# A change to a kernel

A Trainium2 kernel in raw Bass. Each change is traced through the code before it is run; then its result is given, and at the end why.

## The inputs

The reference program's inputs, by name, type and shape:

~~~text
x: float32 [2, 2048, 512]
ctx_1024: float32 [2, 128, 512]
mask_Bx1x1xS2_ik0: int32 [2, 1, 1, 128]
mask_1x1xSxS2_ik0: int32 [1, 1, 2048, 128]
g_xattn: float32 [1]
g_ffn: float32 [1]
L0_xattn_Wq: float32 [512, 512]
L0_xattn_bq: float32 [512]
L0_xattn_Wk: float32 [512, 512]
L0_xattn_bk: float32 [512]
L0_xattn_Wv: float32 [512, 512]
L0_xattn_bv: float32 [512]
L0_ffn_router: float32 [512, 8]
L0_ffn_experts_gate: float32 [8, 512, 256]
L0_ffn_experts_up: float32 [8, 512, 256]
L0_ffn_experts_down: float32 [8, 256, 512]
L0_ffn_shared_gate: float32 [512, 512]
L0_ffn_shared_up: float32 [512, 512]
L0_ffn_shared_down: float32 [512, 512]
~~~

## The kernel

This version passes the check below. Parts that the changes do not touch are left out, as marked.

~~~python
from contextlib import ExitStack
import concourse.bass as bass
import numpy as np
from concourse import mybir
F32, F16 = mybir.dt.float32, mybir.dt.float16
I32, U32 = mybir.dt.int32, mybir.dt.uint32
ALU = mybir.AluOpType
ACT = mybir.ActivationFunctionType
AX = mybir.AxisListType
P = 128
B, S, E = 2, 2048, 512
T = 128
H, D = 16, 32
NX, DX, DS, TOP = 8, 256, 512, 2
TOK = B * S
NT = TOK // P
EC = E // P
HG = H // EC
# ... lines 19 to 24 stand in the diff
X_SCALE = 1024.0
W_TOP = 16384.0
H_TOP = 16384.0
TINY = 2.0 ** -100
SMALL = 2.0 ** -40
LO_UP = 2048.0
EXPONENT = 0x7F800000
def build(nc, x, ctx_t, pad, sub, gates, wq_t, wk_t, wv_t, bq, bk, bv, router, w_gu, w_down, s_gu, s_down, out):
    x_tiles = x.rearrange("b (j p) d -> (b j) p d", p=P)
    out_tiles = out.rearrange("b (j p) d -> (b j) p d", p=P)
    sub_tiles = sub.rearrange("a b (j p) t -> (a b j) p t", p=P)
    HALF = NT // B
# ... lines 37 to 43 stand in the diff
            return ctx.enter_context(nc.sbuf_tensor(name, shape, dt))
        def sems(names):
            return [ctx.enter_context(nc.semaphore(n)) for n in names.split()]
        bank = [ctx.enter_context(nc.psum_tensor(f"bank{i}", [P, 512], F32)) for i in range(8)]
        SPREAD_COLS = 24
        CH = 2048
        XD = DX // P * E
        SD = DS // P * E
        EXPERT_CHUNKS, DOWN_CHUNKS = NX * EC * 2 * DX // CH, NX * XD // CH
        SHARED_AT = (EXPERT_CHUNKS + 1) * 2 * CH
        SDOWN_AT = SHARED_AT + 4 * CH
        weights = sb("weights", [P, (SDOWN_AT + 3 * SD) // 2])
        gu = weights[:, :].bitcast(F16)
        def slot(i):
            return weights[:, i * CH:(i + 1) * CH]
        def raw(i):
            return weights[:, bass.ds((i + 1) * CH, CH)]
        def halves(i):
            return [gu[:, bass.ds((2 * i + k) * CH, CH)] for k in range(2)]
        def shared_halves(i):
            return [gu[:, SHARED_AT + (2 * i + k) * CH:SHARED_AT + (2 * i + k + 1) * CH] for k in range(2)]
        swd = gu[:, SDOWN_AT:SDOWN_AT + 3 * SD].rearrange("p (a n) -> p a n", a=3)
        wq_raw, sd_raw = slot(EXPERT_CHUNKS), slot(2)
        ident = sb("ident", [P, P])
        ident16 = sb("ident16", [P, P], F16)
        before = sb("before", [P, P], F16)
        ones = sb("ones", [P, P], F16)
        pad_raw = sb("pad_raw", [P, B, T], I32)
        pad_bias = sb("pad_bias", [P, B, T])
        pad_keep = sb("pad_keep", [P, B, T])
        gate_raw = sb("gate_raw", [P, 2])
        gate = sb("gate", [P, 2])
        bq_s = sb("bq_s", [P, EC])
        bk_s = sb("bk_s", [P, EC])
        router_s = sb("router_s", [P, EC, NX])
        router_w = sb("router_w", [P, 2, EC, NX], F16)
        half_power = sb("half_power", [P, 1])
        peak = sb("peak", [P, P])
        peak_all = sb("peak_all", [P, SPREAD_COLS])
        peak_top = sb("peak_top", [P, 1])
        peak_diag = sb("peak_diag", [P, P])
        ones_f = sb("ones_f", [P, P])
        w_scale = sb("w_scale", [P, 6])
        w_back = sb("w_back", [P, 6])
        h_scale = sb("h_scale", [P, 1])
        half_back = sb("half_back", [P, 1])
        f_back = sb("f_back", [P, 1])
        expert_no = sb("expert_no", [P, NX])
        region_at = sb("region_at", [P, NX])
        token_no = sb("token_no", [P, HALF, B], I32)
        step_at = sb("step_at", [P, NT])
        upto_e = sb("upto_e", [P, NX, NX])
        slot_no = sb("slot_no", [P, SLOTS])
        zeros_i = sb("zeros_i", [P, LISTS // P], I32)
        seen = sb("seen", [P, NX], F16)
        prob_all = sb("prob_all", [P, NT * TOP])
        row_list = sb("row_list", [P, NT * TOP])
        row_all = sb("row_all", [P, NT * TOP], U32)
        slot_row = sb("slot_row", [P, SLOTS], I32)
        slot_expert = sb("slot_expert", [P, SLOTS], I32)
        ARENA = 23 * 1024
        arena = sb("arena", [P, ARENA])
        top = [0]
        def carve(cols):
            top[0] += cols
            assert top[0] <= ARENA, top[0]
            return arena[:, top[0] - cols:top[0]]
        wq = carve(EC * E).bitcast(F16).rearrange("p (a n) -> p a n", a=2)
        k_t = carve(B * EC * T).rearrange("p (c b t) -> p c b t", b=B, c=EC)
        vaug = carve(B * H * (D + 1)).rearrange("p (b h d) -> p b h d", b=B, h=H)
        score = [carve(H * T) for _ in range(2)]
        wk_s = score[0].rearrange("p (c n) -> p c n", c=EC)
        wv_s = score[1].rearrange("p (c n) -> p c n", c=EC)
        probs_t = [carve(HG * T) for _ in range(2)]
        x_in = [carve(E) for _ in range(2)]
        DOWN_END = (DOWN_CHUNKS + 1) * CH
        assert top[0] >= DOWN_END
        xn = [carve(E) for _ in range(2)]
        x_res = [carve(E) for _ in range(2)]
        x_halves = carve(E).bitcast(F16)
        x_hi, x_lo = x_halves[:, 0:E], x_halves[:, E:2 * E]
        q_t = [carve(E) for _ in range(2)]
        attn = carve(E)
        x1 = [carve(E) for _ in range(2)]
        xn2 = [carve(E) for _ in range(2)]
        MIXED_END = top[0]
        bv_s = attn
        ctx_s = arena[:, MIXED_END - 2 * E:MIXED_END].rearrange("p (c n) -> p c n", c=EC)
        x2t = [carve(E).bitcast(F16) for _ in range(2)]
        s_x1, s_t, s_base = carve(E), carve(DS), carve(E)
        s_h_hi, s_h_lo = carve(DS // 2).bitcast(F16), carve(DS // 2).bitcast(F16)
        sub_raw = carve(T).bitcast(I32)
        sub_bias = carve(T)
        mask_bias = [carve(T) for _ in range(2)]
        peaks_of = [carve(H) for _ in range(2)]
        peaks_neg = carve(HG)
        stats = [carve(6) for _ in range(2)]
        stats2 = [carve(6) for _ in range(2)]
        mv, mv2 = [carve(2) for _ in range(2)], [carve(2) for _ in range(2)]
        norm, norm2 = [carve(3) for _ in range(2)], [carve(3) for _ in range(2)]
        inv_sum = carve(H)
        logit_top, logit_neg = carve(1), carve(1)
        r_exp, r_sum, r_inv, r_prob, r_top = carve(NX), carve(1), carve(1), carve(NX), carve(NX)
        r_idx = carve(NX).bitcast(U32)
        r_idxf = carve(TOP)
        first = [carve(NX) for _ in range(2)]
        second = [carve(NX) for _ in range(2)]
        chosen = [carve(NX // 2).bitcast(F16) for _ in range(2)]
        at_row = carve(NX)
        junk = [carve(NX) for _ in range(2)]
        row_f = carve(TOP)
        LAST_LISTS = 8
        row_i = [carve(TOP).bitcast(U32) for _ in range(2 + LAST_LISTS)]
        tok_i = [carve(1).bitcast(I32) for _ in range(2 + LAST_LISTS)]
        reached = carve(NX * NT)
        n_tiles, upto, ahead = carve(NX), carve(NX), carve(NX)
        below = carve(NX * NX)
        passed = carve(SLOTS * NX)
        passed_n = carve(SLOTS * NX)
        expert_f, row_sf = carve(SLOTS), carve(SLOTS)
        later = carve(NT * TOP * (NX - 1))
        row_slots = carve(NT * TOP)
        top[0] = 0
        down = carve(DOWN_END).bitcast(F16)
        def by_expert(w):
            return w.rearrange("p (x n) -> p x n", n=XD)
        def down_raw(i):
            if i in (0, 3):
                return slot(EXPERT_CHUNKS)
            at = {1: DOWN_CHUNKS, 2: DOWN_CHUNKS - 1}[i] * CH
            return arena[:, at:at + CH]
        def down_halves(i):
            by_half = down[:, 2 * i * CH:2 * (i + 1) * CH].rearrange("p (x a n) -> p x a n", a=2, n=XD)
            return by_half[:, :, 0], by_half[:, :, 1]
        id_in = [carve(1).bitcast(I32) for _ in range(4)]
        xg = [carve(E) for _ in range(4)]
        g_hi = [carve(E // 2).bitcast(F16) for _ in range(2)]
        g_lo = [carve(E // 2).bitcast(F16) for _ in range(2)]
        g_act = [carve(DX) for _ in range(2)]
        g_h = [carve(DX) for _ in range(2)]
        g_h_hi = [carve(DX // 2).bitcast(F16) for _ in range(2)]
        g_h_lo = [carve(DX // 2).bitcast(F16) for _ in range(2)]
        g_top = carve(1)
        g_size = [carve(1) for _ in range(4)]
        g_scale = [carve(1) for _ in range(2)]
        g_ht = carve(DX).bitcast(F16)
        g_y = [carve(E) for _ in range(2)]
        assert top[0] <= MIXED_END
        top[0] = MIXED_END
        f_x = [carve(E).bitcast(F16) for _ in range(2)]
        f_x1 = [[carve(E) for _ in range(B)] for _ in range(2)]
        f_idx = [carve(B * TOP).bitcast(U32) for _ in range(2)]
        f_act = [carve(DS) for _ in range(2)]
        f_h = [carve(DS) for _ in range(2)]
        f_h_hi = [carve(DS // 2).bitcast(F16) for _ in range(2)]
        f_h_lo = [carve(DS // 2).bitcast(F16) for _ in range(2)]
        def row_at(i):
            return weights[:, i * E:(i + 1) * E]
        f_y = [[[row_at(4 * u + 2 * b + k) for k in range(TOP)] for b in range(B)] for u in range(2)]
        f_out = [[row_at(8 + 2 * u + b) for b in range(B)] for u in range(2)]
        small_in, kv_in, v_in, wq_in = sems("small_in kv_in v_in wq_in")
        shared_in, sdown_in, down_peak_in = sems("shared_in0 shared_in1"), *sems("sdown_in down_peak_in")
        expert_in, down_in = sems("expert_in0 expert_in1 expert_in2"), sems("down_in0 down_in1 down_in2 down_in3")
        x_here, res_here, xn2_out, x1_out, rows_out = (
            sems(f"{n}0 {n}1") for n in ("x_here", "res_here", "xn2_out", "x1_out", "rows_out"))
        x2t_out, s_x1_here, s_base_out, sp_passed = sems("x2t_out s_x1_here s_base_out sp_passed")
        sub_here, list_zero = sems("sub_here list_zero")
        id_here, xg_here = (sems(f"{n}0 {n}1 {n}2 {n}3") for n in ("id_here", "xg_here"))
        y_out = sems("y_out0 y_out1")
        f_x_here, f_x1_here, f_y_here, f_out_done = (sems(f"{n}0 {n}1") for n in ("f_x_here", "f_x1_here", "f_y_here", "f_out_done"))
        dve_passed, pool_passed, peak_step, peak_read = sems("dve_passed pool_passed peak_step peak_read")
        const_set, pool_set, peak_set, peak_moved, diag_ready, scale_set, prep_hi, prep_lo, kv_mm, kv_set, gate_set, router_hi, router_lo = sems(
            "const_set pool_set peak_set peak_moved diag_ready scale_set prep_hi prep_lo kv_mm kv_set gate_set router_hi router_lo")
        ln1_stats, ln1_mv, ln1_eps, ln1_std, ln1_norm, xn_ready = sems("ln1_stats ln1_mv ln1_eps ln1_std ln1_norm xn_ready")
        xt_done, hi_ready, lo_ready, q_done, q_ready = sems("xt_done hi_ready lo_ready q_done q_ready")
        sub_set, mask_half, mask_set = sems("sub_set mask_half mask_set")
        s_done, max_done, shift_done, exp_done, pt_done, pt_ready, av_done, neg_done = sems(
            "s_done max_done shift_done exp_done pt_done pt_ready av_done neg_done")
        inv_done, attn_done = sems("inv_done0 inv_done1"), sems("attn_done0 attn_done1")
        x1_ready, ln2_stats, ln2_mv, ln2_eps, ln2_std, xn2_ready = sems(
            "x1_ready ln2_stats ln2_mv ln2_eps ln2_std xn2_ready")
        x2t_done, x2t_hi_ready, x2t_ready, logits_done, logit_max, logit_shift, r_exp_done, r_inv_done, r_top_done = sems(
            "x2t_done x2t_hi_ready x2t_ready logits_done logit_max logit_shift r_exp_done r_inv_done r_top_done")
        r_idx_done, first_done, chosen_done, rank_done, at_row_done, row_f_done, row_ready, tok_ready, seen_done, seen_zero = sems(
            "r_idx_done first_done chosen_done rank_done at_row_done row_f_done row_ready tok_ready seen_done seen_zero")
# ... lines 229 to 237 left out
        def live(n, total):
            return not isinstance(n, int) or 0 <= n < total
        def need(eng, sem, value):
            if not isinstance(value, int) or value > 0:
                eng.wait_ge(sem, value)
        def hold(eng, passed_by, *waits):
            for sem, value in waits:
                need(eng, sem, value)
            if not all(isinstance(value, int) for _, value in waits):
# ... lines 247 to 292 left out
        def list_at(n, u):
            return 2 + n - (NT - LAST_LISTS) if isinstance(n, int) and n >= NT - LAST_LISTS else u
# ... lines 295 to 307 left out
        def _(sp):
# ... lines 309 to 314 left out
            def body(J, v):
                n, j, u = tile(J, v, LX1 + 1)
                if live(n, NT):
                    sp.wait_ge(x1_ready, n + 1)
                    sp.dma_start(x1_dram[bass.ds(j * P + u * S, P), :], x1[u]).then_inc(x1_out[u], 16)
                n, j, u = tile(J, v, LX2 + 1)
                if live(n, NT):
                    sp.wait_ge(xn2_ready, n + 1)
                    sp.dma_start(xn_dram[bass.ds(j * P + u * S, P), :], xn2[u]).then_inc(xn2_out[u], 16)
                    if u == 0:
                        sp.wait_ge(x2t_ready, n + 1)
                        sp.dma_start(xt_dram[bass.ds(j, 1)].rearrange("a p d -> (a p) d"), x2t[u]).then_inc(x2t_out, 16)
                n, j, u = tile(J, v, 0)
                if live(n, NT):
                    need(sp, xn_ready, n - 1)
                    sp.dma_start(x_in[u], x_tiles[bass.ds(j + u * HALF, 1)].rearrange("a p d -> (a p) d")).then_inc(x_here[u], 16)
                    if u == 0:
                        need(sp, sub_set, j)
                        sp.dma_start(sub_raw, sub_tiles[bass.ds(j, 1)].rearrange("a p d -> (a p) d")).then_inc(sub_here, 16)
                n, j, u = tile(J, v, LX1 - 1)
                if live(n, NT):
                    need(sp, x1_ready, n - 1)
                    sp.dma_start(x_res[u], x_tiles[bass.ds(j + u * HALF, 1)].rearrange("a p d -> (a p) d")).then_inc(res_here[u], 16)
                n, j, u = tile(J, v, LB)
                if live(n, NT) and u == 1:
                    store_base(j)
                n, j, u = tile(J, v, LD - 1)
                if live(n, NT) and u == 1:
                    fetch_x1(j)
            def store_base(j):
                hold(sp, sp_passed, (s_base_done, j + 1))
                sp.dma_start(x1_dram[bass.ds(j * P + S, P), :], s_base).then_inc(s_base_out, 16)
            def fetch_x1(j):
                hold(sp, sp_passed, (x1_out[1], 16 * (j + 1)))
                hold(sp, sp_passed, (s_base_done, j))
                sp.dma_start(s_x1, x1_dram[bass.ds(j * P + S, P), :]).then_inc(s_x1_here, 16)
            def load_down(i):
                sp.dma_start(down_raw(i), down_src(i)).then_inc(down_in[i], 16)
            def beside(it):
                if it == 1:
                    sp.dma_start(wv_s, wv_t).then_inc(v_in, 16)
                if it == NT:
                    sp.wait_ge(prep_lo, EXPERT_LO + EXPERT_CHUNKS)
                    load_down(0)
            def store_x1(n):
                sp.wait_ge(x1_ready, n + 1)
                sp.dma_start(x1_dram[n // 2 * P + n % 2 * S:n // 2 * P + n % 2 * S + P, :], x1[n % 2]).then_inc(x1_out[n % 2], 16)
            def store_xn(n):
                sp.wait_ge(xn2_ready, n + 1)
                sp.dma_start(xn_dram[n // 2 * P + n % 2 * S:n // 2 * P + n % 2 * S + P, :], xn2[n % 2]).then_inc(xn2_out[n % 2], 16)
            pipeline(sp, body, NT, LAST, beside=beside, head=HEAD1)
            store_x1(N30)
            store_xn(N29)
            sp.wait_ge(av_done, EC * NT)
            load_down(1)
            load_down(2)
            sp.wait_ge(prep_lo, DOWN_LO + 1)
            load_down(3)
            store_xn(N30)
            store_x1(N31)
            sp.wait_ge(x2t_ready, N30 + 1)
            sp.dma_start(xt_dram[N30 // 2:N30 // 2 + 1].rearrange("a p d -> (a p) d"), x2t[0]).then_inc(x2t_out, 16)
            store_xn(N31)
            store_base(J27)
            fetch_x1(J29)
            sp.wait_ge(x2t_out, 16 * HALF)
            for u in range(2):
                sp.wait_ge(x1_out[u], 16 * HALF)
                sp.wait_ge(xn2_out[u], 16 * HALF)
                sp.wait_ge(rows_out[u], 16 * TOP * HALF)
            sp.wait_ge(plan_ready, 1)
            sp.drain().then_inc(pass1_over, 1)
            sp.wait_ge(pass1_over, 5)
            def body2(J, v):
                s, j, u = tile(J, v, 0, 4, SPAN2)
# ... lines 390 to 396 stand in the diff
                    sp.wait_ge(fu_done, FIRST + n - 1)
                    sp.dma_start(f_x[u], xt_dram[bass.ds(n, 1)].rearrange("a p d -> (a p) d")).then_inc(f_x_here[u], 16)
                n, j, u = tile(J, v, 1)
                if live(n, HALF):
                    need(sp, f_out_ready, B * (n - 1))
                    for b in range(B):
                        sp.dma_start(f_x1[u][b], x1_dram[bass.ds(n * P + b * S, P), :]).then_inc(f_x1_here[u], 16)
            def beside2(it):
                if it == 3:
                    store_base(J29)
                    fetch_x1(J31)
                if it == 7:
                    store_base(J31)
                if it == SLOTS:
                    sp.wait_ge(s_base_out, 16 * HALF)
                if it >= SLOTS:
                    body3((it - SLOTS) // 2, (it - SLOTS) % 2)
            pipeline(sp, body2, SLOTS, LAG2, SPAN2, beside=beside2)
            pipeline(sp, body3, HALF, LAG3, start=LAG2)
        @block.gpsimd
        def _(pool):
            g = nc.gpsimd
            g.memset(ident[:, :], 0.0).then_inc(pool_set, 1)
            g.memset(ones[:, :], 1.0).then_inc(pool_set, 1)
            g.memset(half_power[:, :], -0.5).then_inc(pool_set, 1)
            g.memset(zeros_i[:, :], 0).then_inc(pool_set, 1)
            g.memset(seen[:, :], 0.0).then_inc(seen_zero, 1)
# ... lines 424 to 430 stand in the diff
                            pattern=[[1, P]], channel_multiplier=-1).then_inc(const_set, 1)
            g.iota(expert_no[:, :], [[1, NX]], base=0, channel_multiplier=0, allow_small_or_imprecise_dtypes=True).then_inc(const_set, 1)
            g.iota(region_at[:, :], [[REGION, NX]], base=0, channel_multiplier=0, allow_small_or_imprecise_dtypes=True).then_inc(const_set, 1)
            g.iota(token_no[:, :, :], [[P, HALF], [S, B]], base=0, channel_multiplier=1).then_inc(const_set, 1)
            g.iota(step_at[:, :], [[P, NT]], base=0, channel_multiplier=0, allow_small_or_imprecise_dtypes=True).then_inc(const_set, 1)
            g.iota(slot_no[:, :], [[1, SLOTS]], base=0, channel_multiplier=0, allow_small_or_imprecise_dtypes=True).then_inc(const_set, 1)
            g.iota(upto_e[:, :, :], [[1, NX], [-1, NX]], base=0, channel_multiplier=0, allow_small_or_imprecise_dtypes=True).then_inc(const_set, 1)
            pool.wait_ge(small_in, 96)
            pool.wait_ge(const_set, 8)
            g.tensor_scalar(upto_e[:, :, :], upto_e[:, :, :], 0.0, None, ALU.is_ge).then_inc(const_set, 1)
            g.tensor_scalar(pad_bias[:, :, :], pad_raw[:, :, :], 0.0, MASKED, ALU.is_equal, ALU.mult).then_inc(const_set, 1)
# ... lines 442 to 456 stand in the diff
                g.tensor_scalar(norm2[u][:, 0:1], mv2[u][:, 1:2], EPS, None, ALU.add).then_inc(ln2_eps, 1)
                pool.wait_ge(ln2_eps, n + 1)
                g.tensor_tensor(norm2[u][:, 1:2], norm2[u][:, 0:1], half_power[:, :], ALU.pow).then_inc(ln2_std, 1)
            def body(J, v):
                def shift(k):
                    n, j, u = tile(J, v, LS)
                    if live(n, NT):
                        pool.wait_ge(max_done, group(n, k))
                        sc = score[u].rearrange("p (h t) -> p h t", h=H)[:, k * HG:(k + 1) * HG, :]
                        mx = peaks_of[u][:, k * HG:(k + 1) * HG].unsqueeze(2).to_broadcast([P, HG, T])
                        g.tensor_tensor(sc, sc, mx, ALU.subtract).then_inc(shift_done, 1)
                shift(0)
                n, j, u = tile(J, v, LS - 1)
                if live(n, NT):
                    if u == 0:
                        hold(pool, pool_passed, (sub_here, 16 * (j + 1)))
                        g.tensor_scalar(sub_bias, sub_raw, 0.0, MASKED, ALU.is_equal, ALU.mult).then_inc(sub_set, 1)
                    pool.wait_ge(sub_set, j + 1)
                    need(pool, max_done, group(n - 2, EC - 1))
                    g.tensor_tensor(mask_bias[u], sub_bias, pad_keep[:, u, :], ALU.mult).then_inc(mask_half, 1)
                shift(1)
                if live(n, NT):
                    pool.wait_ge(mask_half, n + 1)
                    g.tensor_tensor(mask_bias[u], mask_bias[u], pad_bias[:, u, :], ALU.add).then_inc(mask_set, 1)
                shift(2)
                n, j, u = tile(J, v, LX1)
                if live(n, NT):
                    second_norm(n, u)
                n, j, u = tile(J, v, 0)
                if live(n, NT):
                    hold(pool, pool_passed, (ln1_mv, n + 1))
                    g.tensor_scalar(norm[u][:, 0:1], mv[u][:, 1:2], EPS, None, ALU.add).then_inc(ln1_eps, 1)
                    pool.wait_ge(ln1_eps, n + 1)
                    g.tensor_tensor(norm[u][:, 1:2], norm[u][:, 0:1], half_power[:, :], ALU.pow).then_inc(ln1_std, 1)
                    hold(pool, pool_passed, (ln1_std, n + 1))
                    g.tensor_scalar(norm[u][:, 2:3], mv[u][:, 0:1], norm[u][:, 1:2], -1.0, ALU.mult, ALU.mult).then_inc(ln1_norm, 1)
                n, j, u = tile(J, v, LK)
                if live(n, NT):
                    rows_of(n, j, u)
            pipeline(pool, body, NT, LAST, head=HEAD1)
            second_norm(N31, 1)
            for n in (N28, N29, N30, N31):
                rows_of(n, n // 2, n % 2)
            g.drain().then_inc(pass1_over, 1)
            pool.wait_ge(pass1_over, 5)
            def body2(J, v):
                s, j, u = tile(J, v, 0, 4, SPAN2)
                if live(s, SLOTS):
                    hold(pool, pool_passed, (gt_done, s - 3), (id_here[u], 16 * (j + 1)))
                    g.indirect_dma_start(xg[u], None, xn_dram, bass.IndirectOffsetOnAxis(ap=id_in[u], axis=0)).then_inc(xg_here[u], 16)
            def body3(J, v):
                n, j, u = tile(J, v, 1)
                if live(n, HALF):
                    need(pool, f_y_here[u], 16 * B * TOP * j)
                    g.tensor_copy(f_idx[u], row_all[:, bass.ds(n * (B * TOP), B * TOP)]).then_inc(f_idx_ready, 1)
                    hold(pool, pool_passed, (f_idx_ready, n + 1), (f_out_ready, B * (n - 1)))
                    for b in range(B):
                        for k in range(TOP):
                            at = b * TOP + k
                            g.indirect_dma_start(f_y[u][b][k], None, y_dram,
                                                 bass.IndirectOffsetOnAxis(ap=f_idx[u][:, at:at + 1], axis=0)).then_inc(f_y_here[u], 16)
            def beside2(it):
                if it == SLOTS + 1:
                    for u in range(2):
                        pool.wait_ge(y_out[u], 16 * ((SLOTS + 1 - u) // 2))
                if it >= SLOTS:
                    body3((it - SLOTS) // 2, (it - SLOTS) % 2)
            pipeline(pool, body2, SLOTS, LAG2, SPAN2, beside=beside2)
            pipeline(pool, body3, HALF, LAG3, start=LAG2)
        @block.scalar
        def _(act):
# ... lines 528 to 536 left out
            def body(J, v):
# ... lines 538 to 552 left out
                    need(act, fd_done, j)
                    a.activation(s_h_hi, s_t, ACT.Copy, scale=1.0 / LO_UP).then_inc(f_h_hi_done, 1)
                take_probs(0)
                if isinstance(J, int) and SPAN1 * J + v == NT + LV - 1:
                    act.wait_ge(q_done, NT)
                    down_high(0)
                n, j, u = tile(J, v, 1)
                if live(n, NT):
                    act.wait_ge(ln1_norm, n + 1)
                    need(act, xt_done, n - 1)
                    a.activation(xn[u], x_in[u], ACT.Identity, scale=norm[u][:, 1:2], bias=norm[u][:, 2:3]).then_inc(xn_ready, 1)
                take_probs(1)
                n, j, u = tile(J, v, LQ)
                if live(n, NT):
                    act.wait_ge(xt_done, n + 1)
                    need(act, q_done, n)
                    a.activation(x_hi, bank[0][:, :], ACT.Copy, scale=X_SCALE).then_inc(hi_ready, 1)
                exponent(0)
                n, j, u = tile(J, v, LR)
                if live(n, NT):
                    act.wait_ge(logit_shift, n + 1)
                    need(act, r_idx_done, n)
                    a.activation(r_exp, bank[1][:, 0:NX], ACT.Exp, scale=w_back[:, 4:5], bias=logit_neg, accum_out=r_sum).then_inc(r_exp_done, 1)
                if isinstance(J, int):
                    midway(SPAN1 * J + v)
                elif v == 0:
                    split_high(J)
                exponent(1)
                take_probs(2)
                n, j, u = tile(J, v, LX2)
                if live(n, NT):
                    act.wait_ge(x2t_done, n + 1)
                    need(act, logits_done, n - 1)
                    if u == 0:
                        need(act, x2t_out, 16 * j)
                    else:
                        need(act, fu_done, j)
                    a.activation(x2t[u][:, 0:E], bank[1][:, :], ACT.Copy, scale=X_SCALE).then_inc(x2t_hi_ready, 1)
                take_probs(3)
                n, j, u = tile(J, v, LG)
                if live(n, NT) and u == 1:
                    act.wait_ge(fu_done, j + 1)
                    need(act, f_h_lo_done, j)
                    a.activation(s_t, bank[G_BANK][:, :], ACT.Tanh, scale=half_back[:, :]).then_inc(f_act_ready, 1)
                exponent(2)
                n, j, u = tile(J, v, LS)
                if live(n, NT):
                    act.wait_ge(neg_done, n + 1)
                    for h in range(H - HG, H):
                        sc = score[u][:, h * T:(h + 1) * T]
                        last = a.activation(sc, sc, ACT.Exp, bias=peaks_neg[:, h - H + HG:h - H + HG + 1])
                    last.then_inc(exp_done, 1)
                n, j, u = tile(J, v, LQ)
                if live(n, NT):
                    act.wait_ge(q_done, n + 1)
                    need(act, s_done, group(n - 2, EC - 1))
                    for c in range(EC):
                        last = a.activation(q_t[u][:, c * P:(c + 1) * P], bank[0][:, c * P:(c + 1) * P], ACT.Identity,
                                            scale=w_back[:, 0:1], bias=bq_s[:, c:c + 1])
                    last.then_inc(q_ready, 1)
            def load_expert(i):
                act.dma_start(raw(i), expert_src(i)).then_inc(expert_in[expert_group(i)], 16)
            def beside(it):
                if it == 0:
                    for i in range(2):
                        act.dma_start(slot(i), shared_src(i)).then_inc(shared_in[i], 16)
                    act.dma_start(sd_raw, s_down_flat).then_inc(sdown_in, 16)
# ... lines 620 to 625 stand in the diff
                        load_expert(i)
                if it == SHARED_IT + 2:
                    act.wait_ge(scale_set, 3)
                    a.activation(shared_halves(0)[0], slot(0), ACT.Copy, scale=w_scale[:, 5:6]).then_inc(prep_hi, 1)
                if it == 7:
                    act.wait_ge(peak_step, 3 + DOWN_CHUNKS)
                    for i in range(2, 6):
                        load_expert(i)
                if it == 9:
                    act.wait_ge(prep_lo, SDOWN_LO + 1)
                    for i in range(2):
                        load_expert(i)
                if it == SPREAD_IT:
                    act.wait_ge(scale_set, 6)
            def midway(it):
                if it == SHARED_IT + 3:
                    a.activation(shared_halves(1)[0], slot(1), ACT.Copy, scale=w_scale[:, 5:6]).then_inc(prep_hi, 1)
                if it == SHARED_IT + 4:
                    act.wait_ge(scale_set, 4)
                    a.activation(swd[:, 0, :], sd_raw, ACT.Copy, scale=w_scale[:, 3:4]).then_inc(prep_hi, 1)
                if it == SHARED_IT + 5:
                    act.wait_ge(prep_hi, SDOWN_HI + 1)
                    a.activation(swd[:, 2, :], swd[:, 0, :], ACT.Copy, scale=1.0 / LO_UP).then_inc(prep_hi, 1)
            def down_high(i):
                act.wait_ge(prep_lo, DOWN_LO + (3 if i == 3 else 0))
                act.wait_ge(down_in[i], 16)
                a.activation(down_halves(i)[0], by_expert(down_raw(i)), ACT.Copy, scale=w_scale[:, 2:3]).then_inc(prep_hi, 1)
            def split_high(J):
                i = J - SPLIT_J
                act.wait_ge(prep_lo, EXPERT_LO + i)
                a.activation(halves(i)[0], raw(i), ACT.Copy, scale=w_scale[:, 1:2]).then_inc(prep_hi, 1)
            def router_exp(n):
                act.wait_ge(logit_shift, n + 1)
                act.wait_ge(r_idx_done, n)
                a.activation(r_exp, bank[LOGIT_BANK[n]][:, 0:NX], ACT.Exp, scale=w_back[:, 4:5], bias=logit_neg, accum_out=r_sum).then_inc(r_exp_done, 1)
            def shared_tanh(j):
                act.wait_ge(fu_done, j + 1)
                act.wait_ge(f_h_lo_done, j)
                a.activation(s_t, bank[GATE_BANK[j]][:, :], ACT.Tanh, scale=half_back[:, :]).then_inc(f_act_ready, 1)
            def shared_high(j):
                act.wait_ge(f_h_ready, j + 1)
                act.wait_ge(fd_done, j)
                a.activation(s_h_hi, s_t, ACT.Copy, scale=1.0 / LO_UP).then_inc(f_h_hi_done, 1)
            pipeline(act, body, NT, LAST, beside=beside, head=HEAD1)
            router_exp(N29)
            shared_high(J27)
            act.wait_ge(x2t_done, N30 + 1)
            act.wait_ge(logits_done, N29)
            act.wait_ge(x2t_out, 16 * (HALF - 1))
            a.activation(x2t[0][:, 0:E], bank[TURN_BANK[N30]][:, :], ACT.Copy, scale=X_SCALE).then_inc(x2t_hi_ready, 1)
            act.wait_ge(x2t_done, N31 + 1)
            act.wait_ge(q_done, NT)
            a.activation(x_hi, bank[TURN_BANK[N31]][:, :], ACT.Copy, scale=X_SCALE).then_inc(x2t_hi_ready, 1)
            router_exp(N30)
            router_exp(N31)
            a.drain().then_inc(pass1_over, 1)
            act.wait_ge(av_done, EC * NT)
            down_high(1)
            shared_tanh(J29)
            down_high(2)
            shared_high(J29)
            shared_tanh(J31)
            act.wait_ge(pass1_over, 5)
            def body2(J, v):
                s, j, u = tile(J, v, 3, 2, SPAN2)
                if live(s, SLOTS):
                    act.wait_ge(g_ht_done, s + 1)
# ... lines 693 to 695 left out
                if live(s, SLOTS):
                    act.wait_ge(g_y_ready, s + 1)
                    act.dma_start(y_dram[bass.ds(s * P, P), :], g_y[u]).then_inc(y_out[u], 16)
# ... lines 699 to 713 left out
            def body3(J, v):
# ... lines 715 to 720 left out
                if live(n, HALF):
                    for b in (1, 0):
                        act.wait_ge(f_out_ready, B * n + 2 - b)
                        act.dma_start(out_tiles[bass.ds(n + b * HALF, 1)].rearrange("a p d -> (a p) d"), f_out[u][b]).then_inc(f_out_done[u], 16)
# ... lines 725 to 741 left out
        def _(dve):
            d = nc.vector
            dve.wait_ge(pool_set, 6)
# ... lines 745 to 760 left out
            def scale_of(i, col, least=TINY):
# ... lines 762 to 764 left out
                bits = w_back[:, i:i + 1].bitcast(I32)
# ... lines 766 to 800 left out
            def body(J, v):
# ... lines 802 to 811 left out
                def normalise(half, lag):
                    n, j, u = tile(J, v, lag)
                    if live(n, NT):
# ... lines 815 to 819 left out
                        d.tensor_tensor(attn[:, half * hs * D:(half + 1) * hs * D].rearrange("p (h d) -> p h d", h=hs), av[:, :, 0:D],
                                        inv.unsqueeze(2).to_broadcast([P, hs, D]), ALU.mult).then_inc(attn_done[half], 1)
# ... lines 822 to 860 left out
                if isinstance(J, int) and SPAN1 * J + v == NT + LV - 1:
                    down_low(0)
                normalise(0, LV)
                if isinstance(J, int):
# ... lines 865 to 891 left out
                if live(n7, NT):
# ... lines 893 to 896 left out
                    d.tensor_scalar(prob_all[:, bass.ds(n7 * TOP, TOP)], r_top[:, 0:TOP], r_inv, gate[:, 1:2], ALU.mult, ALU.mult)
                    dve.wait_ge(first_done, n7 + 1)
                    d.tensor_tensor(chosen[u7], first[u7], second[u7], ALU.add).then_inc(chosen_done, 1)
                if live(n8, NT):
                    at = list_at(n8, u8)
                    dve.wait_ge(row_f_done, n8 + 1)
                    if at == u8:
                        need(dve, rows_out[u8], 16 * TOP * j8)
                    d.tensor_copy(row_i[at], row_f).then_inc(row_ready, 1)
                    d.tensor_copy(row_list[:, bass.ds(n8 * TOP, TOP)], row_f)
# ... lines 907 to 910 left out
                if isinstance(J, int) and SPAN1 * J + v == EXPERT_IT + 1:
                    top_peaks(3)
                if isinstance(J, int) and SPAN1 * J + v == EXPERT_IT + 2:
# ... lines 914 to 928 left out
            def shared_base(j, at=G_BANK):
# ... lines 930 to 932 left out
                d.scalar_tensor_tensor(s_base, bank[at][:, :], f_back[:, :], s_x1, ALU.mult, ALU.add).then_inc(s_base_done, 1)
# ... lines 934 to 1005 left out
            def plan():
# ... lines 1007 to 1009 left out
                link(d.tensor_tensor(r3, bank[0][:, 0:NX].unsqueeze(2).to_broadcast([P, NX, NT]),
                                     step_at[:, :].unsqueeze(1).to_broadcast([P, NX, NT]), ALU.is_gt))
                link(d.tensor_reduce(n_tiles, r3, AX.X, ALU.add))
                d.tensor_scalar(ahead, n_tiles, -float(P), float(REGION), ALU.mult, ALU.add)
                link(d.tensor_tensor(le, upto_e[:, :, :], n_tiles.unsqueeze(1).to_broadcast([P, NX, NX]), ALU.mult))
# ... lines 1015 to 1017 left out
                link(d.tensor_tensor(p3, slot_no[:, :].unsqueeze(2).to_broadcast([P, SLOTS, NX]),
                                     upto.unsqueeze(1).to_broadcast([P, SLOTS, NX]), ALU.is_ge))
                link(d.tensor_tensor(pn, p3, ahead.unsqueeze(1).to_broadcast([P, SLOTS, NX]), ALU.mult))
# ... lines 1021 to 1026 left out
            def rows_to_slots():
                l3 = later.rearrange("p (r e) -> p r e", e=NX - 1)
                link(d.tensor_tensor(l3, row_list[:, :].unsqueeze(2).to_broadcast([P, NT * TOP, NX - 1]),
                                     region_at[:, 1:NX].unsqueeze(1).to_broadcast([P, NT * TOP, NX - 1]), ALU.is_ge))
                link(d.tensor_tensor(l3, l3, ahead[:, 0:NX - 1].unsqueeze(1).to_broadcast([P, NT * TOP, NX - 1]), ALU.mult))
# ... lines 1032 to 1046 left out
            def rows_listed(n):
# ... lines 1048 to 1052 left out
                d.tensor_copy(row_i[list_at(n, u)], row_f).then_inc(row_ready, 1)
# ... lines 1054 to 1082 left out
            def last_rows():
# ... lines 1084 to 1089 left out
                d.tensor_tensor(attn[:, hs * D:2 * hs * D].rearrange("p (h d) -> p h d", h=hs), av[:, :, 0:D],
                                inv.unsqueeze(2).to_broadcast([P, hs, D]), ALU.mult).then_inc(attn_done[1], 1)
# ... lines 1092 to 1163 left out
            def body3(J, v):
# ... lines 1165 to 1169 left out
                if live(n, HALF):
                    def prob(b, k):
                        return prob_all[:, bass.ds(n * (B * TOP) + (b * TOP + k), 1)]
# ... lines 1173 to 1206 left out
        def _(pe):
# ... lines 1208 to 1228 left out
            pe.wait_ge(pool_set, 6)
# ... lines 1230 to 1244 left out
            def it_is_first(n, k):
                return isinstance(n, int) and n == 0 and k == 0
            def shared(c, part, half, dc):
                at = (2 * c + part) * DS + dc * P
                return gu[:, bass.ds(SHARED_AT + (2 * (at // CH) + half) * CH + at % CH, P)]
            def shared_product(dst, x, part, dcs):
                for dc in dcs:
                    for c in range(EC):
                        x_hi_c, x_lo_c = x[:, c * P:(c + 1) * P], x[:, E + c * P:E + (c + 1) * P]
                        at = dst[:, dc * P:(dc + 1) * P]
                        t.matmul(at, shared(c, part, 0, dc), x_hi_c, start=(c == 0), stop=False)
                        t.matmul(at, shared(c, part, 0, dc), x_lo_c, start=False, stop=False)
                        last = t.matmul(at, shared(c, part, 1, dc), x_hi_c, start=False, stop=(c == EC - 1))
# ... lines 1258 to 1266 left out
            def body(J, v):
# ... lines 1268 to 1287 left out
                def mix_values(k):
                    n, j, u = tile(J, v, LV)
                    if live(n, NT):
# ... lines 1291 to 1297 left out
                        for h in range(HG):
                            at = (k % 2 * HG + h) * (D + 1)
                            last = t.matmul(bank[A_BANK][:, at:at + D + 1], probs_t[k % 2][:, h * P:(h + 1) * P],
                                            vaug[:, u, k * HG + h, :], start=True, stop=True)
                        last.then_inc(av_done, 1)
                def queries(chunks):
                    n, j, u = tile(J, v, LQ)
                    if live(n, NT):
# ... lines 1306 to 1308 left out
                        for co in chunks:
                            dst = bank[0][:, co * P:(co + 1) * P]
                            for ci in range(EC):
                                at = ci * E + co * P
                                xs = slice(ci * P, (ci + 1) * P)
                                t.matmul(dst, wq[:, 0, at:at + P], x_hi[:, xs], start=(ci == 0), stop=False)
                                t.matmul(dst, wq[:, 0, at:at + P], x_lo[:, xs], start=False, stop=False)
                                last = t.matmul(dst, wq[:, 1, at:at + P], x_hi[:, xs], start=False, stop=(ci == EC - 1))
                        if chunks[-1] == EC - 1:
                            last.then_inc(q_done, 1)
                def shared_up(half):
                    n, j, u = tile(J, v, LU + half)
                    if live(n, NT) and u == 1:
                        if half == 0:
                            pe.wait_ge(x2t_ready, n + 1)
                            need(pe, f_h_ready, j)
                            if isinstance(j, int) and j == 0:
                                pe.wait_ge(prep_lo, SHARED_LO + 2)
                        shared_product(bank[U_BANK], x2t[u], 1, (2 * half, 2 * half + 1))
                def shared_rest(half):
# ... lines 1329 to 1336 left out
                    if live(n, NT) and u == 1:
                        if half == 0:
                            pe.wait_ge(f_h_lo_done, j + 1)
                            if isinstance(j, int) and j == 0:
# ... lines 1341 to 1372 left out
                if isinstance(J, int) and SPAN1 * J + v == EXPERT_IT + 1:
                    turn_peaks(3)
                if isinstance(J, int) and SPAN1 * J + v == EXPERT_IT + 2:
# ... lines 1376 to 1450 left out
            def body2(J, v):
# ... lines 1452 to 1464 left out
                if live(s, SLOTS):
                    e = pe.value_load(slot_expert[0:1, bass.ds(s, 1)], min_val=0, max_val=NX - 1)
# ... lines 1467 to 1469 left out
                    split_product(bank[2 + u][:, :], g_hi[u], g_lo[u],
                                  lambda c: gu[:, bass.ds(e * (2 * CH) + c * w, w)],
                                  lambda c: gu[:, bass.ds(e * (2 * CH) + (CH + c * w), w)]).then_inc(gu_done, 1)
                s, j, u = tile(J, v, 3, 2, SPAN2)
                if live(s, SLOTS):
                    e = pe.value_load(slot_expert[0:1, bass.ds(s, 1)], min_val=0, max_val=NX - 1)
                    pe.wait_ge(g_ht_ready, s + 1)
                    need(pe, g_y_ready, s - 1)
                    if isinstance(s, int) and s == 0:
                        pe.wait_ge(prep_lo, ALL_LO)
                    split_product(bank[6 + u][:, :], g_ht[:, 0:DX], g_ht[:, DX:2 * DX],
                                  lambda c: down[:, bass.ds(e * (2 * XD) + c * E, E)],
                                  lambda c: down[:, bass.ds(e * (2 * XD) + (XD + c * E), E)], DX // P).then_inc(gd_done, 1)
# ... lines 1483 to 1512 left out
def kernel(**inputs):
# ... lines 1514 to 1523 left out
    gate_up = np.concatenate([got["L0_ffn_experts_gate"], got["L0_ffn_experts_up"]], axis=-1)
    shared_gate_up = np.concatenate([got["L0_ffn_shared_gate"], got["L0_ffn_shared_up"]], axis=-1)
# ... lines 1526 to 1545 left out
    args = [nc.dram_tensor(k, v.shape, mybir.dt.from_np(v.dtype), kind="ExternalInput").ap() for k, v in arrays.items()]
    out = nc.dram_tensor("out", (B, S, E), F32, kind="ExternalOutput").ap()
# ... lines 1548 to 1550 left out
~~~

## The check

Each version is built for the chip and then run in the instruction-level simulator with its race detector on. The run must end, and the outputs must be finite and agree with the reference within bounds. A version can fail by a data race, a semaphore race, a deadlock, NaN or inf, wrong values, a read of memory that it has not written, or a refusal by the build. The simulator fills memory that was never written with NaN and refuses most reads of bytes that still belong to an earlier tile. The race detector takes semaphore waits and drains, with what follows from them, as order. Queue order serves between TensorE's matmuls and transposes, except in the row-tile case below; on another engine it does not order a compute instruction's write after an earlier compute instruction's read, whatever the distance. It also counts as data races, when nothing orders them, two engines on one PSUM bank and 32-partition quadrant, reads included; two matmuls from different row tiles of one tiling mode into one bank and quadrant; and two Pool instructions in which different Q7 cores both read or both write the same 16 partitions, the cores being counted from each operand's start partition. A wait on an engine's compute instruction covers its earlier compute instructions. Most reads of SBUF or PSUM bytes last written under another tensor's name are refused, padding included.

## Change 1, to the kernel above

~~~diff
--- before.py
+++ after.py
@@ -19,6 +19,7 @@
 REGION = TOK
 SLOTS = TOK * TOP // P + NX - 1
 LISTS = (NX + 1) * REGION
+LINE = 16
 EPS = 1e-5
 MASKED = -1e30
 LOWEST = -3e38
@@ -37,7 +38,7 @@
     x1_dram = nc.dram_tensor("x1_rows", [TOK, E], F32).ap()
     xn_dram = nc.dram_tensor("normed_rows", [TOK, E], F32).ap()
     xt_dram = nc.dram_tensor("normed_transposed", [HALF, P, 2 * E], F16).ap()
-    list_dram = nc.dram_tensor("token_of_row", [LISTS, 1], I32).ap()
+    list_dram = nc.dram_tensor("token_of_row", [LISTS, LINE], I32).ap()
     y_dram = nc.dram_tensor("expert_rows", [SLOTS * P, E], F32).ap()
     with ExitStack() as ctx:
         def sb(name, shape, dt=F32):
@@ -390,7 +391,7 @@
                 if live(s, SLOTS):
                     need(sp, xg_here[u], 16 * j)
                     r = sp.value_load(slot_row[0:1, bass.ds(s, 1)], min_val=0, max_val=LISTS - P)
-                    sp.dma_start(id_in[u], list_dram[bass.ds(r, P), :]).then_inc(id_here[u], 16)
+                    sp.dma_start(id_in[u], list_dram[bass.ds(r, P), 0:1]).then_inc(id_here[u], 16)
             def body3(J, v):
                 n, j, u = tile(J, v, 0)
                 if live(n, HALF):
@@ -424,7 +425,6 @@
             g.memset(ones_f[:, :], 1.0).then_inc(pool_set, 1)
             g.memset(peak[:, :], 0.0).then_inc(pool_set, 1)
             pool.wait_ge(pool_set, 6)
-            pool.dma_start(list_dram.rearrange("(p n) a -> p (n a)", p=P), zeros_i[:, :]).then_inc(list_zero, 16)
             g.affine_select(out=ident[:, :], in_=ident[:, :], compare_op=ALU.not_equal, fill=1.0, base=0,
                             pattern=[[-1, P]], channel_multiplier=1).then_inc(const_set, 1)
             g.affine_select(out=before[:, :], in_=ones[:, :], compare_op=ALU.is_gt, fill=0.0, base=0,
@@ -442,15 +442,16 @@
             pool.wait_ge(const_set, 10)
             g.tensor_scalar(pad_keep[:, :, :], pad_bias[:, :, :], 0.0, None, ALU.is_equal).then_inc(const_set, 1)
             pool.wait_ge(const_set, 11)
-            pool.wait_ge(list_zero, 16)
             def rows_of(n, j, u):
                 at = list_at(n, u)
+                if isinstance(n, int) and n == 0:
+                    pool.wait_ge(list_zero, 16)
                 if at == u:
                     need(pool, rows_out[u], 16 * TOP * j)
                 g.tensor_copy(tok_i[at], token_no[:, :, :].rearrange("p j b -> p (j b)")[:, bass.ds(n, 1)]).then_inc(tok_ready, 1)
                 hold(pool, pool_passed, (tok_ready, n + 1), (row_ready, n + 1))
                 for k in range(TOP):
-                    g.indirect_dma_start(list_dram, bass.IndirectOffsetOnAxis(ap=row_i[at][:, k:k + 1], axis=0),
+                    g.indirect_dma_start(list_dram[:, 0:1], bass.IndirectOffsetOnAxis(ap=row_i[at][:, k:k + 1], axis=0),
                                          tok_i[at], None).then_inc(rows_out[u], 16)
             def second_norm(n, u):
                 hold(pool, pool_passed, (ln2_mv, n + 1))
@@ -620,6 +621,10 @@
                 if it == 1:
                     for i in range(DOWN_CHUNKS):
                         act.dma_start(slot(3 + i), down_src(i)).then_inc(down_peak_in, 16)
+                if it == 4:
+                    lines = list_dram.rearrange("(p n) a -> p (n a)", p=P).rearrange("p (a n) -> p a n", a=LINE)
+                    act.wait_ge(pool_set, 6)
+                    act.dma_start(lines, zeros_i[:, :].unsqueeze(1).to_broadcast([P, LINE, LISTS // P])).then_inc(list_zero, 16)
                 if it == 3:
                     act.wait_ge(prep_lo, 1)
                     for i in (6, 7):
~~~

### Trace

1. The hunks in order.
   - `LINE = 16` is a new constant.
   - `list_dram` grows from `[LISTS, 1]` to `[LISTS, LINE]` of I32 in DRAM.
   - The SP read in `body2` takes `list_dram[bass.ds(r, P), 0:1]` into `id_in[u]`, with semaphore `id_here[u]`.
   - The Pool zero fill is removed from the prologue (`zeros_i`, `list_zero`).
   - The prologue's `pool.wait_ge(list_zero, 16)` is removed. A wait on the same value goes into `rows_of`, guarded by `isinstance(n, int) and n == 0`, and the scatter target becomes `list_dram[:, 0:1]`.
   - ACT's `beside` gets a fill at `it == 4`, with a wait on `pool_set` and an increment of `list_zero`.

2. Shapes of the new fill. TOK = 2·2048 = 4096 and REGION = 4096, so LISTS = 9·4096 = 36864. LISTS // P is 288, which is the width of `zeros_i`.
   The view `"(p n) a -> p (n a)"` gives [128, 288·16] = [128, 4608]. The second rearrange `"p (a n) -> p a n", a=LINE` gives [128, 16, 288].
   The source is `zeros_i[:, :].unsqueeze(1).to_broadcast([P, LINE, LISTS // P])`, also [128, 16, 288], with step 0 on the middle dim. The sizes agree, and 16·288 = 4608 covers every column of every line.

3. Is that access pattern legal for an ACT DMA? The partition dim stays outermost at 128, and the innermost run is 288·4 = 1152 bytes on both sides. The repeat is on the source only.
   The Trainium skill's DMA page says that a source may repeat and only a destination must name each element once. There is no cast, since both sides are I32. Descriptors come to 128·16 = 2048 over 16 engines, 128 each, far below 65,535. The operand is legal.

4. Is `zeros_i` written before ACT reads it? The memsets that increment `pool_set` are `ident`, `ones`, `half_power`, `zeros_i`, `ones_f` and `peak`, six in all; `seen` increments `seen_zero` instead. `act.wait_ge(pool_set, 6)` therefore needs every one of them. No printed line writes `zeros_i` again, so the long-lived read has no later writer to race with.

5. Could the moved wait block for ever? ACT issues the fill at iteration 4, and the wait put right before it is on `pool_set` 6, reached by Pool's first instructions without help from ACT.
   Pool meets `list_zero` only at `rows_of(0)`, at iteration LK. That tile must first go through normalisation, scores, values, second norm, router and ranking before its list rows exist.
   Suppose Pool waited early all the same: ACT's fill at iteration 4 would have to depend on something Pool does after `rows_of(0)`. Tile 0's router exponent on ACT stands behind many tile stages. The values of LK and HEAD1 are in left-out lines, but other conditions in ACT's `beside` use `it == 7` and `it == 9`, so 4 is an ordinary unrolled iteration. No cycle appears.

6. Is the wait emitted at all? It depends on n being a Python int for tile 0 at lag LK. If the rolled loop already held that tile, `isinstance(n, int)` would be false and the scatters would race with the fill.
   The pipeline body is left out, but the printed lines bound it. `live` returns true for any non-int n, so the rolled part cannot contain a negative tile at any lag.
   After Pool's pipeline come `rows_of` for N28 to N31, so in-pipeline rows end at tile 27, at iteration 27 + LK. After SP's pipeline comes `store_base(J27)`, so base tile 27, at iteration 27 + LB, did not run inside. Hence LB is at least LK + 1.
   With `store_base` run for u == 1 tiles, a rolled iteration holding base tile −1 would store at a negative j. So the rolled part starts at base tile 0 or later, where the LK tile is at least 1. Tile 0 of `rows_of` is thus unrolled, its n is 0, and the wait stands in the code.

7. Are all scatters and reads after the fill? Tile 0 waits `list_zero` at 16, the full increment of the only DMA on that semaphore. Later tiles' scatters are issued by the same Pool queue after that wait, so they follow the landed data.
   First trip: n=0, u=0, at=0; wait, copy to `tok_i[0]`, two scatters. Middle trip: n=14, u=0, at=0; `rows_out[0]` at 16·2·7 = 224 protects the lists. Last: n=31, at = 2+31−24 = 9, a buffer of its own among ten. The choice of buffer and the `rows_out` counts did not change.

8. SP's reads in pass 2 also touch rows that no scatter wrote, where the fill supplies the 0. Pool's `g.drain().then_inc(pass1_over, 1)` comes after its wait on `list_zero`, and SP waits `pass1_over` at 5. SP waits both `rows_out` semaphores at 16·TOP·HALF = 512 too. Fill and scatters are both ordered before every read.

9. The new read: `list_dram[bass.ds(r, P), 0:1]` is [128, 1] with row step 16 elements, into `id_in[u]`, [128, 1] I32. `max_val=LISTS - P` bounds rows, and the tensor still has LISTS rows, so the last line read is 36863. One 4-byte element goes to each partition, and the sliced last dim keeps step 1.

10. Does the scatter address row·16? `list_dram[:, 0:1]` starts at element 0, and its axis 0 steps 16. `IndirectOffsetOnAxis(..., axis=0)` names an axis of the operand. If the offset is scaled by that axis's step, row 4096 goes to element 65536, the element that the SP read takes at r = 4096.
   If the builder scaled by the sliced shape instead, tokens would land at element 4096, and the read at r = 4096 would get the fill's 0, giving wrong values. The Trainium skill does not say which, and no printed line has another sliced indirect target. Taken as an offset along the access pattern's axis, it agrees with the read. This remains the open risk.

11. Neighbours on ACT: at `it == 4` only this DMA is added, and its step does not replace a wait of another load. DMA order against ACT's other loads does not matter, since it shares no bytes with them. SBUF use is unchanged; DRAM grows to 36864·64 bytes, about 2.4 MB. Pool's removed prologue wait covered only the list.

12. Weighing: ordering, shapes and initialisation close. The riskiest new access is the strided scatter, ordered by `pool.wait_ge(list_zero, 16)` in the unrolled tile 0, with its row step read from `list_dram[:, 0:1]`. A wrong scaling there would show as finite wrong values. The forecast is a pass.

Verdict before the run: it passes the check (chance of passing: 77 in 100).

### Result

The version was refused by the build.

~~~text
ValueError: Your last dimension for token_of_row ap.ap=[[16, 128]] isn't contiguous! This results in O(n) DMAs for 1 element each. Fix or silence with `dma_start(..., allow_slow_non_contiguous=True)` or `with nc.allow_non_contiguous_dma(reason=...)`, which add [1, 1] padding
  line 415, in _: pipeline(sp, body2, SLOTS, LAG2, SPAN2, beside=beside2)
  line 256, in pipeline: written_out(range(start, head * span))
  line 253, in written_out: body(it // span, it % span)
  line 394, in body2: sp.dma_start(id_in[u], list_dram[bass.ds(r, P), 0:1]).then_inc(id_here[u], 16)
~~~

## Trying a fix

The message refuses `list_dram[bass.ds(r, P), 0:1]` in SP's `body2`. Widening `list_dram` to `[LISTS, LINE]` makes rows step LINE = 16 elements; the slice keeps one, leaving `[[16, 128]]`, 128 being P. Before, the rows joined into one contiguous run. The hunk that slices the read set it off. Without the flag or the context manager that the message names, the read has to end in a contiguous run, so it must take whole lines, and `id_in` must hold LINE columns, with column 0 as the gather's offset. The scatter into `list_dram[:, 0:1]`, built later in the Pool block, has the same strided single element, so it should write whole lines from a widened `tok_i`. Buffers of their own serve better than wider arena pieces, which would push `xg[3]` onto `x_halves`, perhaps still read in pass 2.

~~~diff
--- before.py
+++ after.py
@@ -156,5 +156,5 @@
         LAST_LISTS = 8
         row_i = [carve(TOP).bitcast(U32) for _ in range(2 + LAST_LISTS)]
-        tok_i = [carve(1).bitcast(I32) for _ in range(2 + LAST_LISTS)]
+        tok_i = [sb(f"tok_i{i}", [P, LINE], I32)[:, :] for i in range(2 + LAST_LISTS)]
         reached = carve(NX * NT)
         n_tiles, upto, ahead = carve(NX), carve(NX), carve(NX)
@@ -177,5 +177,5 @@
             by_half = down[:, 2 * i * CH:2 * (i + 1) * CH].rearrange("p (x a n) -> p x a n", a=2, n=XD)
             return by_half[:, :, 0], by_half[:, :, 1]
-        id_in = [carve(1).bitcast(I32) for _ in range(4)]
+        id_in = [sb(f"id_in{i}", [P, LINE], I32)[:, :] for i in range(4)]
         xg = [carve(E) for _ in range(4)]
         g_hi = [carve(E // 2).bitcast(F16) for _ in range(2)]
@@ -392,5 +392,5 @@
                     need(sp, xg_here[u], 16 * j)
                     r = sp.value_load(slot_row[0:1, bass.ds(s, 1)], min_val=0, max_val=LISTS - P)
-                    sp.dma_start(id_in[u], list_dram[bass.ds(r, P), 0:1]).then_inc(id_here[u], 16)
+                    sp.dma_start(id_in[u], list_dram[bass.ds(r, P), :]).then_inc(id_here[u], 16)
             def body3(J, v):
                 n, j, u = tile(J, v, 0)
@@ -449,8 +449,8 @@
                 if at == u:
                     need(pool, rows_out[u], 16 * TOP * j)
-                g.tensor_copy(tok_i[at], token_no[:, :, :].rearrange("p j b -> p (j b)")[:, bass.ds(n, 1)]).then_inc(tok_ready, 1)
+                g.tensor_copy(tok_i[at], token_no[:, :, :].rearrange("p j b -> p (j b)")[:, bass.ds(n, 1)].to_broadcast([P, LINE])).then_inc(tok_ready, 1)
                 hold(pool, pool_passed, (tok_ready, n + 1), (row_ready, n + 1))
                 for k in range(TOP):
-                    g.indirect_dma_start(list_dram[:, 0:1], bass.IndirectOffsetOnAxis(ap=row_i[at][:, k:k + 1], axis=0),
+                    g.indirect_dma_start(list_dram, bass.IndirectOffsetOnAxis(ap=row_i[at][:, k:k + 1], axis=0),
                                          tok_i[at], None).then_inc(rows_out[u], 16)
             def second_norm(n, u):
@@ -505,5 +505,5 @@
                 if live(s, SLOTS):
                     hold(pool, pool_passed, (gt_done, s - 3), (id_here[u], 16 * (j + 1)))
-                    g.indirect_dma_start(xg[u], None, xn_dram, bass.IndirectOffsetOnAxis(ap=id_in[u], axis=0)).then_inc(xg_here[u], 16)
+                    g.indirect_dma_start(xg[u], None, xn_dram, bass.IndirectOffsetOnAxis(ap=id_in[u][:, 0:1], axis=0)).then_inc(xg_here[u], 16)
             def body3(J, v):
                 n, j, u = tile(J, v, 1)
~~~

List reads and scatters now move contiguous 16-element lines, and the fill has written every column. The fourteen new tensors take 896 bytes per partition beside roughly 206,300, under 208 KiB. Semaphore counts stay the same. Removing the small arena pieces moves later pieces down by 4 or 10 columns, with no new neighbour found where pass 2 begins. What remains is the build's view of the broadcast copy and of ACT's fill, which the first refusal may have hidden. Chance of passing: 80 in 100.

The patched version passed the check.

The run confirms that whole-line reads and scatters build and give right values; the patched version was not run on a chip. The patch cures the fault and keeps `LINE`, but gives up one-element accesses: each row now moves 64 bytes. "so it must take whole lines" is too strong, since two adjacent columns would also end in a step of 1. The sliced scatter was never built alone, so its refusal is unproven, as is the need for separate buffers. That the moved arena pieces meet no new neighbour was judged without the left-out lines that use many of them, so it rests on the run that passed.

## Why change 1 failed

The deciding rule is the builder's: in raw Bass, a plain DMA whose DRAM side, once a dimension of size 1 has dropped out, ends in a dimension with a step above 1 is refused unless it carries the allowing flag or stands under the context manager. The Trainium skill's DMA page gives the cost behind it, one descriptor per element. Before the change `list_dram` had one column, so neighbouring rows were neighbouring elements and the same read was contiguous.

On a chip. The build refuses this version, so no program exists and nothing reaches a chip.

The trace in hindsight. Step 9 went wrong. It formed the right shape, "[128, 1] with row step 16 elements", then closed on "the sliced last dim keeps step 1", as if a dimension of size 1 still counted as the last one. The DMA page's rule on a strided last dim should have been applied there. Step 3 checked run length and descriptor count for the fill, but the SP read got no such check.

Step 12 therefore ranked the scatter as the riskiest access and passed over the read. Step 10's doubt about how the sliced scatter scales its row offset stays open: the build stopped at the SP read, and the patched version scatters whole lines, so its pass does not test the slice either. The fill and the ordering that steps 4 to 8 found were not run in this version, but the patched version keeps them and passes.

To carry over. When, in raw Bass, a DRAM tensor gains columns and a plain DMA still reads one column of it, drop the size-1 dimension and look at the step of what is left: a step above 1 is a non-contiguous last dimension, which this builder refuses unless the DMA carries the allowing flag or stands under the context manager that the message names. Moving whole lines makes the pattern contiguous again without either.
